# A change to a kernel

A Trainium2 kernel in Tile for eight cores. Each change is traced through the code before it is run; then its result is given, and at the end why.

## The inputs

From the reference program:

~~~python
kernel_name = 'mk_xattn_seq_d1_seqx_r2_03d48e'
~~~

The reference program's inputs, by name, type and shape, before any split over the cores:

~~~text
x: bfloat16 [4, 1024, 1024]
ctx_2048: bfloat16 [4, 1601, 1024]
mask_Bx1xSxS2_ff0: bfloat16 [4, 1, 1024, 1601]
L0_xattn_Wq: bfloat16 [1024, 1024]
L0_xattn_bq: bfloat16 [1024]
L0_xattn_Wk: bfloat16 [1024, 256]
L0_xattn_bk: bfloat16 [256]
L0_xattn_Wv: bfloat16 [1024, 256]
L0_xattn_bv: bfloat16 [256]
L0_xattn_Wo: bfloat16 [1024, 1024]
L0_xattn_bo: bfloat16 [1024]
L0_xattn_gamma: bfloat16 [1024]
L0_xattn_beta: bfloat16 [1024]
~~~

## The kernel

This version passes the check below.

~~~python
from contextlib import ExitStack
from concourse import bass, mybir
from concourse.libnrt import PhysicalAddress, logical_to_physical_core_id
from concourse.kernels.custom_comms.mesh import tile_mesh_allgather_device
from concourse.masks import make_identity
from concourse.replica_groups import get_dma_mask_from_physical
F32 = mybir.dt.float32
BF16 = mybir.dt.bfloat16
AF = mybir.ActivationFunctionType
ALU = mybir.AluOpType
P = 128
S = 1601
NS = 13
H = 1024
LB = 4
EPS = 1e-6
NARMS = 128
PB = 22
PB2 = 17
SCALE = 32 ** -0.5
RZ_LO, RZ_HI = 1e-30, 1e20
MASK_OFF, MASK_LO, MASK_HI = -300.0, -60.0, 20.0
def input_shard_spec():
    return {
        "x": (("core_a", "core_b"), "hbm", None),
        "ctx_2048": (("core_a", "core_b"), None, None),
        "mask_Bx1xSxS2_ff0": (("core_a", "core_b"), None, "hbm", None),
    }
def rows(s):
    return min(P, S - s * P)
def kernel(tc, ins, outs):
    nc = tc.nc
    x = ins["x"][0]
    ctx = ins["ctx_2048"][0]
    mask = ins["mask_Bx1xSxS2_ff0"][0, 0]
    wq, wk, wv, wo = (ins["L0_xattn_W" + c] for c in "qkvo")
    bq, bk, bv, bo = (ins["L0_xattn_b" + c] for c in "qkvo")
    gamma, beta = ins["L0_xattn_gamma"], ins["L0_xattn_beta"]
    out = outs[0]
    outer = ExitStack()
    es = ExitStack()
    with outer:
        const = outer.enter_context(tc.sbuf_pool(name="const", bufs=1))
        late = outer.enter_context(ExitStack())
        ec = es.enter_context
        outer.push(es)
        two = ec(tc.sbuf_pool(name="two", bufs=2))
        four = ec(tc.sbuf_pool(name="four", bufs=4))
        pp = ec(tc.sbuf_pool(name="pp", bufs=PB))
        ps_s = ec(tc.psum_pool(name="ps_s", bufs=3))
        ps_m = ec(tc.psum_pool(name="ps_m", bufs=1))
        x_sb = const.tile([P, LB, H], BF16, name="x_sb")
        wqp = const.tile([P, 2, 8, 4, P], BF16, name="wqp")
        wk_sb = const.tile([P, 8, 256], BF16, name="wk_sb")
        wv_sb = const.tile([P, 8, 256], BF16, name="wv_sb")
        brow = const.tile([10, P], BF16, name="brow")
        bvb = const.tile([P, 256], BF16, name="bvb")
        ctxT = const.tile([P, 8, NS * P], BF16, name="ctxT")
        KT = const.tile([P, 2, NS * P], BF16, name="KT")
        V = const.tile([P, NS, 8, 34], BF16, name="V")
        biasc = const.tile([P, 10], F32, name="biasc")
        mhalf = const.tile([P, 1], F32, name="mhalf")
        epst = const.tile([P, 1], F32, name="epst")
        rzall = const.tile([P, LB, 32], F32, name="rzall")
        mok = const.tile([P, 2, LB, 2], F32, name="mok")
        mcnt = const.tile([P, 3, LB, 2], F32, name="mcnt")
        ones = const.tile([P, 1], BF16, name="ones")
        warm = const.tile([P, 512], BF16, name="warm")
        flags = const.tile([1, 8, 16], F32, name="flags")
        ident = const.tile([P, P], BF16, name="ident")
        blocks = [(0, P), (P, P), (2 * P, P), (3 * P, 64), (3 * P + 64, 64)]
        NB = len(blocks)
        recv = [nc.dram_tensor(f"recv{i}", [8, n, H], BF16) for i, (_, n) in enumerate(blocks)]
        cc = ec(tc.collective(replica_groups=[list(range(8))], shared_outs=[r[:] for r in recv] + [flags[:]], sems=NB + 7))
        ec(tc.manual_schedule())
        early = ExitStack()
        outer.push(early)
        pp2 = early.enter_context(tc.sbuf_pool(name="pp2", bufs=PB2, side="right"))
        ps2 = ExitStack()
        outer.push(ps2)
        ps_x = [ps2.enter_context(tc.psum_pool(name="ps_x", bufs=1))]
        x_r = x.rearrange("(b p) h -> p b h", p=P)
        wq_r = wq[:, :].rearrange("(k p) n -> p k n", p=P)
        wk_r = wk[:, :].rearrange("(k p) n -> p k n", p=P)
        wv_r = wv[:, :].rearrange("(k p) n -> p k n", p=P)
        wo_r = wo[:, :].rearrange("(k p) n -> p k n", p=P)
        ld = nc.sync.dma_start
        ctx_nat = {}
        mask_nat = {}
        wq_st = {}
        def load_ctx(s):
            t = pp2.tile([P, H], BF16, name="q")
            ctx_nat[s] = t
            n = rows(s)
            ld(out=t[:n, :], in_=ctx[s * P : s * P + n, :])
        def load_mask(lb):
            t = two.tile([P, S], BF16, name="maskn")
            mask_nat[lb] = t
            ld(out=t[:], in_=mask[lb * P : (lb + 1) * P, :])
        def load_x(lb):
            ld(out=x_sb[:, lb, :], in_=x_r[:, lb, :])
        def load_wq(c, i):
            t = pp2.tile([P, H], BF16, name="q")
            wq_st[c, i] = t
            ld(out=t[:].rearrange("p (k n) -> p k n", k=2), in_=wq_r[:, 2 * i : 2 * i + 2, c * 512 : c * 512 + 512])
        def perm_wq(c, k, op):
            op(wqp[:, c, k].rearrange("p g (j d) -> p g j d", j=4), wq_st[c, k // 2][:, (k % 2) * 512 : (k % 2) * 512 + 512].rearrange("p (j g d) -> p g j d", j=4, g=4))
        ld(out=brow[0:4, :].rearrange("g (j d) -> g j d", j=4), in_=bq[0:512].rearrange("(j g d) -> g j d", j=4, g=4))
        ld(out=brow[4:8, :].rearrange("g (j d) -> g j d", j=4), in_=bq[512:1024].rearrange("(j g d) -> g j d", j=4, g=4))
        ld(out=brow[8:10, :], in_=bk[:].rearrange("(c n) -> c n", c=2))
        load_ctx(0)
        ld(out=wk_sb[:], in_=wk_r)
        load_x(0)
        for i in range(4):
            load_wq(0, i)
        load_ctx(1)
        load_mask(0)
        load_ctx(2)
        load_ctx(3)
        load_ctx(4)
        ld(out=bvb[:], in_=bv[None, :].to_broadcast([P, 256]))
        ld(out=wv_sb[:], in_=wv_r)
        for s in range(5, 9):
            load_ctx(s)
        load_x(1)
        for i in range(4):
            load_wq(1, i)
        nc.vector.memset(warm[:], 0.0)
        make_identity(nc, ident[:])
        nc.vector.memset(V[:, :, :, 32:33], 1.0)
        nc.vector.memset(mhalf[:], -0.5)
        nc.vector.memset(ones[:], 1.0)
        nc.vector.memset(epst[:], EPS)
        xT = {}
        QT = {}
        emT = {}
        onat = {}
        flip = [0]
        now = [-1]
        def misc(shape, dt):
            flip[0] ^= 1
            pool = ps_x[0] if ps_x and flip[0] else ps_m
            return pool.tile(shape, dt, name="m")
        def chunks(n, cost, fn):
            return [(cost, lambda i=i: fn(i)) for i in range(n)]
        def warmup(n):
            t = ps_s.tile([P, 2, 512], F32, name="s")
            for i in range(n):
                nc.tensor.matmul(t[:, i % 2, :], warm[:, 0:P], warm[:], start=True, stop=True)
        def bias_item():
            t = misc([P, 10], BF16)
            nc.tensor.transpose(t[:], brow[:], ident[:10, :10])
            nc.vector.tensor_copy(biasc[:], t[:])
        def xt_item(lb, op=nc.vector.tensor_copy):
            def f(i):
                t = misc([P, 8, P], BF16)
                for k in range(8):
                    nc.tensor.transpose(t[:, k, :], x_sb[:, lb, k * P : (k + 1) * P], ident[:])
                xT[lb] = four.tile([P, 8, P], BF16, name="xT")
                op(xT[lb][:], t[:])
            return chunks(1, 1024, f)
        def ct_item(s, op=nc.vector.tensor_copy):
            def f(i):
                n = rows(s)
                t = misc([P, 8, P], BF16)
                src = ctx_nat.pop(s)
                for k in range(8):
                    nc.tensor.transpose(t[:, k, :n], src[:n, k * P : (k + 1) * P], ident[:n, :n])
                op(ctxT[:, :, s * P : s * P + n], t[:, :, :n])
            return chunks(1, 1024, f)
        def q_item(lb, c):
            st = {}
            def f(i):
                if i == 0:
                    st["t"] = misc([P, 4, P], F32)
                t = st["t"]
                for k in (2 * i, 2 * i + 1):
                    for g in range(4):
                        nc.tensor.matmul(t[:, g, :], wqp[:, c, k, g, :], xT[lb][:, k, :], start=(g == 0 and k == 0), stop=(g == 3 and k == 7))
                if i == 3:
                    q = two.tile([P, 4, P], BF16, name="QT", bufs=3)
                    QT[lb, c] = q
                    nc.vector.tensor_tensor(q[:], t[:], biasc[:, 4 * c : 4 * c + 4, None].to_broadcast([P, 4, P]), ALU.add)
            return chunks(4, 1024, f)
        def qg_item(lb, c, g):
            def f(i):
                t = misc([P, P], F32)
                for k in range(8):
                    nc.tensor.matmul(t[:], wqp[:, c, k, g, :], xT[lb][:, k, :], start=k == 0, stop=k == 7)
                if g == 0:
                    QT[lb, c] = two.tile([P, 4, P], BF16, name="QT", bufs=3)
                nc.vector.tensor_scalar(QT[lb, c][:, g, :], t[:], biasc[:, 4 * c + g : 4 * c + g + 1], None, ALU.add)
            return chunks(1, 1024, f)
        def k_item(ss, c):
            st = {}
            def f(i):
                if i == 0:
                    st["t"] = misc([P, 4, P], F32)
                t = st["t"]
                s = ss[i]
                n = rows(s)
                for k in range(8):
                    nc.tensor.matmul(t[:, i, :n], wk_sb[:, k, c * P : (c + 1) * P], ctxT[:, k, s * P : s * P + n], start=(i == 0 and k == 0), stop=(i == len(ss) - 1 and k == 7))
                if i == len(ss) - 1:
                    w = sum(rows(a) for a in ss)
                    nc.vector.tensor_scalar(KT[:, c, ss[0] * P : ss[0] * P + w], t[:].rearrange("p a b -> p (a b)")[:, 0:w], biasc[:, 8 + c : 9 + c], None, ALU.add)
            return chunks(len(ss), 1024, f)
        v_done = {}
        def v_item(ss, c):
            st = {}
            def f(i):
                if i == 0:
                    st["t"] = misc([P, 4, P], F32)
                t = st["t"]
                s = ss[i]
                n = rows(s)
                for k in range(8):
                    nc.tensor.matmul(t[:n, i, :], ctxT[:, k, s * P : s * P + n], wv_sb[:, k, c * P : (c + 1) * P], start=(i == 0 and k == 0), stop=(i == len(ss) - 1 and k == 7))
                if i == len(ss) - 1:
                    m = len(ss)
                    nc.vector.tensor_tensor(
                        V[:n, ss[0] : ss[0] + m, 4 * c : 4 * c + 4, 0:32],
                        t[:n, 0:m, :].rearrange("p a (h d) -> p a h d", h=4),
                        bvb[:n, None, c * P : (c + 1) * P].to_broadcast([n, m, P]).rearrange("p a (h d) -> p a h d", h=4),
                        ALU.add,
                    )
                    v_done.update({(x, c): now[0] for x in ss})
            return chunks(len(ss), 1024, f)
        def m_item(lb, half):
            def f(i):
                if half == 0:
                    emT[lb] = four.tile([P, NS, P], BF16, name="emT")
                ss = list(range(0, 8)) if half == 0 else list(range(8, NS))
                t = misc([P, 8, P], BF16)
                for i, s in enumerate(ss):
                    n = rows(s)
                    nc.tensor.transpose(t[:n, i, :], mask_nat[lb][:, s * P : s * P + n], ident[:])
                if half == 0:
                    nc.scalar.activation(emT[lb][:, 0:8, :], t[:], AF.Exp)
                else:
                    nc.scalar.activation(emT[lb][:, 8:12, :], t[:, 0:4, :], AF.Exp)
                    nc.scalar.activation(emT[lb][:65, 12, :], t[:65, 4, :], AF.Exp)
            return chunks(1, 1024 if half == 0 else 640, f)
        def mask_range(lb, i):
            hf, kind = divmod(i, 3)
            m = mask_nat[lb][:, hf * 801 : min(S, hf * 801 + 801)]
            d = two.tile([P, 801], BF16, name="mscr", bufs=1)[:, 0 : min(801, S - hf * 801)]
            acc = mcnt[:, kind, lb, hf : hf + 1]
            if kind == 0:
                nc.vector.tensor_scalar(d, m, MASK_LO, 0.0, ALU.is_lt, ALU.add, accum_out=acc)
            elif kind == 1:
                nc.vector.tensor_scalar(d, m, MASK_OFF, 0.0, ALU.is_le, ALU.add, accum_out=acc)
            else:
                nc.vector.tensor_scalar(d, m, MASK_HI, 0.0, ALU.is_gt, ALU.add, accum_out=acc)
        def mask_ok():
            nc.vector.tensor_tensor(mok[:, 0], mcnt[:, 0], mcnt[:, 1], ALU.is_equal)
            nc.vector.tensor_scalar(mok[:, 1], mcnt[:, 2], 0.0, None, ALU.is_equal)
        phases = [(0, 0, 0, P), (1, 0, 0, P), (2, 0, 0, P), (3, 0, 0, P), (0, 1, 0, P), (1, 1, 0, P), (2, 1, 0, P), (3, 1, 0, 64), (3, 1, 64, 64)]
        steps = []
        for ph, (lb, c, l0, nl) in enumerate(phases):
            w = P // nl
            for s0 in range(0, NS, w):
                steps.append((ph, tuple(range(s0, min(NS, s0 + w)))))
        NT = len(steps)
        first = [min(t for t in range(NT) if steps[t][0] == ph) for ph in range(len(phases))]
        s_ps = {}
        p_sb = {}
        def scores(t):
            ph, ss = steps[t]
            lb, c, l0, nl = phases[ph]
            tl = [ps_s.tile([P, 2, 512], F32, name="s") for _ in range(2)]
            for i, s in enumerate(ss):
                n = rows(s)
                for j in range(4):
                    r = slice(32 * j, 32 * j + 32)
                    q = QT[lb, c][r, :, l0 : l0 + nl]
                    o = tl[j // 2][:n, j % 2, i * 4 * nl : (i + 1) * 4 * nl]
                    if nl == P:
                        q = q.rearrange("p g l -> p (g l)")
                    else:
                        o = o.rearrange("p (g l) -> p g l", g=4)
                    nc.tensor.matmul(o, KT[r, c, s * P : s * P + n], q, start=i == 0, stop=i == len(ss) - 1)
            s_ps[t] = tl
        def expo(t, h):
            ph, ss = steps[t]
            nl = phases[ph][3]
            n = rows(ss[0])
            w = len(ss) * 4 * nl
            pool = pp2 if (t < NS and h == 1) else pp
            p = pool.tile([P, 2, 512], BF16, name="q" if pool is pp2 else "p")
            p_sb[t, h] = p
            if w == 512:
                nc.scalar.activation(p[:n].rearrange("p a l -> p (a l)"), s_ps[t][h][:n].rearrange("p a l -> p (a l)"), AF.Exp, scale=SCALE)
            else:
                nc.scalar.activation(p[:n, :, 0:w], s_ps[t][h][:n, :, 0:w], AF.Exp, scale=SCALE)
        def on_pool(t, h):
            return h == 1 and t < NT - 8 and (t < 13 or t % 2 == 1)
        def mult(t, h):
            ph, ss = steps[t]
            lb, c, l0, nl = phases[ph]
            p = p_sb[t, h]
            eng = nc.gpsimd if on_pool(t, h) else nc.vector
            n = rows(ss[0])
            if nl == P:
                v = p[:n].rearrange("p a (g l) -> p (a g) l", l=P)
                eng.tensor_tensor(v, v, emT[lb][:n, ss[0], None, :].to_broadcast([n, 8, P]), ALU.mult)
            else:
                for i, s in enumerate(ss):
                    v = p[:n, :, i * 256 : i * 256 + 256].rearrange("p a (g l) -> p a g l", g=4)
                    eng.tensor_tensor(v, v, emT[lb][:n, s, None, None, l0 : l0 + nl].to_broadcast([n, 2, 4, nl]), ALU.mult)
        av_ps = {}
        av_done = {}
        def av_chunk(ph, h, t):
            lb, c, l0, nl = phases[ph]
            ss = steps[t][1]
            half = nl < P
            slot = (ph, 0) if half else (ph, h)
            opening = t == first[ph] and (h == 0 or not half)
            closing = ss[-1] == NS - 1 and (h == 1 or not half)
            if opening:
                av_ps[slot] = av_pool[0].tile([P, 8, 33], F32, name="m")
            a = av_ps[slot]
            p = p_sb.pop((t, h))
            pf = p[:].rearrange("p a l -> p (a l)")
            for si, s in enumerate(ss):
                n = rows(s)
                for i in range(4 if half else 8):
                    jj = i // 2 if half else i // 4
                    o = jj * 512 + si * 256 + (i % 2) * P if half else i * P
                    to = 4 * h + i if half else i
                    nc.tensor.matmul(
                        a[:, to, :],
                        pf[:n, o : o + P],
                        V[:n, s, 4 * c + 2 * h + jj, 0:33],
                        start=opening and si == 0 and i == 0,
                        stop=closing and si == len(ss) - 1 and i == (3 if half else 7),
                    )
            if closing:
                if half:
                    o = onat[lb, l0] = L["two"].tile([P, 8, 32], BF16, name="onh")[:]
                    rz = rzall[:, lb, 16 + l0 // 8 : 24 + l0 // 8, None]
                else:
                    if lb not in onat:
                        onat[lb] = four.tile([P, 32, 32], BF16, name="onat")
                    h0 = 16 * c + 8 * h
                    o = onat[lb][:, h0 : h0 + 8, :]
                    rz = rzall[:, lb, h0 : h0 + 8, None]
                nc.vector.reciprocal(rz, a[:, :, 32:33])
                nc.vector.tensor_tensor(o, a[:, :, 0:32], rz.to_broadcast([P, 8, 32]), ALU.mult)
                av_done[ph, 1 if half else h] = now[0]
        oT = {}
        yt = {}
        stt = {}
        L = {}
        def open_late():
            early.close()
            L["one"] = lp = late.enter_context(tc.sbuf_pool(name="late", bufs=1, side="right"))
            L["two"] = late.enter_context(tc.sbuf_pool(name="late2", bufs=2, side="right"))
            for nm, shape in (("wo", [P, 8, H]), ("bo", [P, H]), ("ga", [P, H]), ("be", [P, H])):
                L[nm] = lp.tile(shape, BF16, name="l_" + nm)
            ld(out=L["wo"][:], in_=wo_r)
            L["wop"] = lp.tile([P, 2, 2, H], BF16, name="l_wop")
            wo_p = wo[:, :].rearrange("(h jj gp g2 d) n -> h jj gp d g2 n", h=4, jj=2, gp=2, g2=2)
            for h in range(2):
                for jj in range(2):
                    for gp in range(2):
                        p0 = jj * 64 + gp * 32
                        ld(out=L["wop"][p0 : p0 + 32, h], in_=wo_p[2 + h, jj, gp])
            for nm, src in (("bo", bo), ("ga", gamma), ("be", beta)):
                ld(out=L[nm][:], in_=src[None, :].to_broadcast([P, H]))
        def ot_item(lb, k0, k1):
            def f(i):
                if lb not in oT:
                    oT[lb] = L["two"].tile([P, 8, P], BF16, name="oT")
                t = misc([P, 8, P], BF16)
                o = onat[lb][:].rearrange("p h d -> p (h d)")
                for k in range(k0, k1):
                    nc.tensor.transpose(t[:, k - k0, :], o[:, k * P : (k + 1) * P], ident[:])
                nc.vector.tensor_copy(oT[lb][:, k0:k1, :], t[:, 0 : k1 - k0, :])
            return chunks(1, 128 * (k1 - k0), f)
        def oth(key, t, op):
            oT[key] = L["two"].tile([P, 2, P], BF16, name="oTh")
            o = onat[key].rearrange("p h d -> p (h d)")
            for h in range(2):
                nc.tensor.transpose(t[:, h, :], o[:, h * P : (h + 1) * P], ident[:])
            op(oT[key][:], t[:, 0:2, :])
        def oth_item(key):
            return chunks(1, 256, lambda i: oth(key, misc([P, 8, P], BF16), nc.vector.tensor_copy))
        def oph_mm(o, key, h, hf, stop):
            for g2 in range(2):
                nc.tensor.matmul(o, oT[key][:, h, g2 * 64 : g2 * 64 + 64], L["wop"][:, h, g2, hf * 512 : hf * 512 + 512], start=False, stop=stop and g2 == 1)
        def xb_pre(lb):
            yt[lb] = two.tile([P, H], F32, name="yt", bufs=1)
            nc.gpsimd.tensor_tensor(yt[lb][:], x_sb[:, lb, :], L["bo"][:], ALU.add)
        def op_item(lb, hf):
            st = {}
            cs = slice(hf * 512, hf * 512 + 512)
            def f(i):
                if i == 0:
                    st["t"] = misc([P, 512], F32)
                t = st["t"]
                for k in (2 * i, 2 * i + 1):
                    nc.tensor.matmul(t[:], oT[lb][:, k, :], L["wo"][:, k, cs], start=k == 0, stop=k == 7)
                if i == 3:
                    if hf == 0:
                        stt[lb] = two.tile([P, 2, 6], F32, name="stt")
                    nc.vector.tensor_tensor(yt[lb][:, cs], t[:], yt[lb][:, cs], ALU.add)
                    nc.vector.bn_stats(stt[lb][:, hf, :], yt[lb][:, cs])
                    if hf == 1:
                        finish(lb, lb, P)
            return chunks(4, 1024, f)
        yc = {}
        def pre_item(hf):
            lb = LB - 1
            st = {}
            cs = slice(hf * 512, hf * 512 + 512)
            def f(i):
                if i == 0:
                    st["t"] = misc([P, 512], F32)
                t = st["t"]
                if i == 0:
                    nc.tensor.matmul(t[:], ident[:], x_sb[:, lb, cs], start=True, stop=False)
                    nc.tensor.matmul(t[:], ident[:], L["bo"][:, cs], start=False, stop=False)
                else:
                    for k in (2 * i - 2, 2 * i - 1):
                        nc.tensor.matmul(t[:], oT[lb][:, k, :], L["wo"][:, k, cs], start=False, stop=k == 3)
                if i == 2:
                    if hf == 0:
                        yc["hi"] = L["one"].tile([P, H], BF16, name="ychi")
                        yc["lo"] = L["one"].tile([P, H], BF16, name="yclo")
                    nc.vector.tensor_copy(yc["hi"][:, cs], t[:])
                    nc.vector.tensor_tensor(yc["lo"][:, cs], t[:], yc["hi"][:, cs], ALU.subtract)
            return chunks(3, 1024, f)
        def yc_add(o, l0, hf):
            cs = slice(hf * 512, hf * 512 + 512)
            nc.tensor.matmul(o, ident[:, l0 : l0 + 64], yc["hi"][:, cs], start=True, stop=False)
            nc.tensor.matmul(o, ident[:, l0 : l0 + 64], yc["lo"][:, cs], start=False, stop=False)
        def oph_item(l0, hf):
            key = (LB - 1, l0)
            st = {}
            cs = slice(hf * 512, hf * 512 + 512)
            def f(i):
                if i == 0:
                    st["t"] = misc([P, 512], F32)
                    yc_add(st["t"][:64], l0, hf)
                    return
                t = st["t"]
                oph_mm(t[:64], key, i - 1, hf, i == 2)
                if i == 2:
                    if hf == 0:
                        stt[key] = two.tile([P, 2, 6], F32, name="stt")
                        yt[key] = two.tile([P, H], F32, name="yt", bufs=1)
                    nc.vector.tensor_copy(yt[key][:64, cs], t[:64])
                    nc.vector.bn_stats(stt[key][:64, hf, :], yt[key][:64, cs])
                    if hf == 1:
                        finish(key, LB - 1, 64)
            return chunks(3, 1024, f)
        def moments(key, n):
            mv = two.tile([P, 2], F32, name="mv")
            nc.vector.bn_aggr(mv[:n], stt[key][:n].rearrange("p a b -> p (a b)"))
            ve = two.tile([P, 1], F32, name="ve")
            nc.vector.tensor_scalar(ve[:n], mv[:n, 1:2], EPS, None, ALU.add)
            rs = two.tile([P, 1], F32, name="rs")
            nc.gpsimd.tensor_tensor(rs[:n], ve[:n], mhalf[:n], ALU.pow)
            return mv, rs
        dveq = []
        def finish(key, blk, n):
            y = yt[key]
            ob = L["two"].tile([P, H], BF16, name="ob")
            st = {}
            def mom():
                st["m"] = moments(key, n)
            def center(cs):
                nc.vector.scalar_tensor_tensor(y[:n, cs], y[:n, cs], st["m"][0][:n, 0:1], L["ga"][:n, cs], ALU.subtract, ALU.mult)
            def shift(cs):
                nc.vector.scalar_tensor_tensor(ob[:n, cs], y[:n, cs], st["m"][1][:n, 0:1], L["be"][:n, cs], ALU.mult, ALU.add)
            dveq.append(mom)
            for f in (center, shift):
                for cs in (slice(0, 512), slice(512, 1024)):
                    dveq.append(lambda f=f, cs=cs: f(cs))
            dveq.append(lambda: gather(blk, ob))
        def gather(blk, ob):
            r0, n = blocks[blk]
            last = blk == NB - 1
            for arm in tc.SwitchCoreId([mybir.EngineType.Pool, mybir.EngineType.SP], n=NARMS):
                rank = arm.logical % 8
                first_id = arm.logical - rank
                phys = [logical_to_physical_core_id(first_id + r, arm.node_id_4, trn_type="TRN2") for r in range(8)]
                masks = [get_dma_mask_from_physical(phys[r], phys[0]) for r in range(8)]
                if rank == 0:
                    nc.sync.dma_start(out=out[0, r0 : r0 + n, :], in_=ob[:n])
                    if blk == 0:
                        cc.wait_entry_barrier(synchronizes=[recv[blk][:]])
                    if not last:
                        total = sum(bin(m).count("1") for m in masks[1:])
                        cc.wait_inc(cc.sems[blk], total, acquire=[recv[blk][:]])
                    for r in range(1, 8):
                        if last:
                            cc.wait_inc(cc.sems[blk + r - 1], bin(masks[r]).count("1"), acquire=[recv[blk][r]])
                        b = (r % 2) * 512 + r0
                        nc.sync.dma_start(out=out[r // 2, b : b + n, :], in_=recv[blk][r])
                else:
                    to = PhysicalAddress.from_phys(phys[0])
                    sem = cc.sems[blk + rank - 1 if last else blk]
                    cc.remote_dma(recv[blk][rank], ob[:n], remote_sem=sem, pid=to.pnc, routing_id=to.rid, dma_engine_mask=masks[rank])
        def true_max_path():
            with ExitStack() as fs:
                fe = fs.enter_context
                sb = fe(tc.sbuf_pool(name="f_sb", bufs=2))
                psa = fe(tc.psum_pool(name="f_psa", bufs=4))
                psb = fe(tc.psum_pool(name="f_psb", bufs=2))
                fe(tc.manual_schedule())
                mine = nc.dram_tensor("f_mine", [LB * P, H], BF16)
                every = nc.dram_tensor("f_every", [8 * LB * P, H], BF16)
                for lb in range(LB):
                    mk = sb.tile([P, S], BF16, name="mk")
                    nc.sync.dma_start(out=mk[:], in_=mask[lb * P : (lb + 1) * P, :])
                    t = psa.tile([P, 8, P], BF16, name="pa")
                    for k in range(8):
                        nc.tensor.transpose(t[:, k, :], x_sb[:, lb, k * P : (k + 1) * P], ident[:])
                    xt = sb.tile([P, 8, P], BF16, name="xt")
                    nc.vector.tensor_copy(xt[:], t[:])
                    on = sb.tile([P, 32, 32], BF16, name="on")
                    for c in range(2):
                        t = psa.tile([P, 4, P], F32, name="pa")
                        for g in range(4):
                            for k in range(8):
                                nc.tensor.matmul(t[:, g, :], wqp[:, c, k, g, :], xt[:, k, :], start=(g == 0 and k == 0), stop=(g == 3 and k == 7))
                        q = sb.tile([P, 4, P], BF16, name="q")
                        nc.vector.tensor_tensor(q[:], t[:], biasc[:, 4 * c : 4 * c + 4, None].to_broadcast([P, 4, P]), ALU.add)
                        for j in range(4):
                            for g in range(4):
                                r = slice(32 * j, 32 * j + 32)
                                sc = sb.tile([P, S], F32, name="sc")
                                for s0 in range(0, S, 512):
                                    n = min(512, S - s0)
                                    t = psa.tile([P, 512], F32, name="pa")
                                    nc.tensor.matmul(t[:, :n], q[r, g, :], KT[r, c, s0 : s0 + n], start=True, stop=True)
                                    nc.vector.scalar_tensor_tensor(sc[:, s0 : s0 + n], t[:, :n], SCALE, mk[:, s0 : s0 + n], ALU.mult, ALU.add)
                                top = sb.tile([P, 1], F32, name="top")
                                nc.vector.tensor_reduce(top[:], sc[:], mybir.AxisListType.X, ALU.max, negate=True)
                                pr = sb.tile([P, S], BF16, name="pr")
                                nc.scalar.activation(pr[:], sc[:], AF.Exp, bias=top[:])
                                pT = sb.tile([P, NS, P], BF16, name="pT")
                                for ss in (range(0, 8), range(8, NS)):
                                    t = psa.tile([P, 8, P], BF16, name="pa")
                                    for i, s in enumerate(ss):
                                        n = rows(s)
                                        nc.tensor.transpose(t[:n, i, :], pr[:, s * P : s * P + n], ident[:])
                                        nc.vector.tensor_copy(pT[:n, s, :], t[:n, i, :])
                                a = psb.tile([P, 33], F32, name="pb")
                                for s in range(NS):
                                    n = rows(s)
                                    nc.tensor.matmul(a[:], pT[:n, s, :], V[:n, s, 4 * c + j, 0:33], start=s == 0, stop=s == NS - 1)
                                rz = sb.tile([P, 1], F32, name="rz")
                                nc.vector.reciprocal(rz[:], a[:, 32:33])
                                nc.vector.tensor_scalar(on[:, 16 * c + 4 * j + g, :], a[:, 0:32], rz[:], None, ALU.mult)
                    t = psa.tile([P, 8, P], BF16, name="pa")
                    for k in range(8):
                        nc.tensor.transpose(t[:, k, :], on[:].rearrange("p h d -> p (h d)")[:, k * P : (k + 1) * P], ident[:])
                    ot = sb.tile([P, 8, P], BF16, name="ot")
                    nc.vector.tensor_copy(ot[:], t[:])
                    y = sb.tile([P, H], F32, name="y")
                    st = sb.tile([P, 2, 6], F32, name="st")
                    nc.vector.tensor_tensor(y[:], x_sb[:, lb, :], L["bo"][:], ALU.add)
                    for hf in range(2):
                        cs = slice(hf * 512, hf * 512 + 512)
                        t = psa.tile([P, 512], F32, name="pa")
                        for k in range(8):
                            nc.tensor.matmul(t[:], ot[:, k, :], L["wo"][:, k, cs], start=k == 0, stop=k == 7)
                        nc.vector.tensor_tensor(y[:, cs], t[:], y[:, cs], ALU.add)
                        nc.vector.bn_stats(st[:, hf, :], y[:, cs])
                    mv = sb.tile([P, 2], F32, name="mv")
                    nc.vector.bn_aggr(mv[:], st[:].rearrange("p a b -> p (a b)"))
                    rs = sb.tile([P, 1], F32, name="rs")
                    nc.vector.tensor_scalar(rs[:], mv[:, 1:2], EPS, None, ALU.add)
                    nc.gpsimd.tensor_tensor(rs[:], rs[:], mhalf[:], ALU.pow)
                    nc.vector.scalar_tensor_tensor(y[:], y[:], mv[:, 0:1], L["ga"][:], ALU.subtract, ALU.mult)
                    ob = sb.tile([P, H], BF16, name="ob")
                    nc.vector.scalar_tensor_tensor(ob[:], y[:], rs[:, 0:1], L["be"][:], ALU.mult, ALU.add)
                    nc.sync.dma_start(out=mine[lb * P : (lb + 1) * P, :], in_=ob[:])
                tile_mesh_allgather_device(tc, every[:], mine[:], replica_groups=[list(range(8))])
                nc.sync.dma_start(out=out[:, :, :].rearrange("b l h -> (b l) h"), in_=every[:])
        def send_flag():
            z = rzall[:].rearrange("p a h -> p (a h)")
            n = LB * 32
            okm = two.tile([P, 2 * n + 4 * LB], F32, name="yt", bufs=1)
            g = nc.gpsimd
            g.tensor_scalar(okm[:, 0:n], z, RZ_LO, None, ALU.is_ge)
            g.tensor_scalar(okm[:, n : 2 * n], z, RZ_HI, None, ALU.is_le)
            g.tensor_copy(okm[:, 2 * n : 2 * n + 4 * LB], mok[:].rearrange("p a b c -> p (a b c)"))
            ok = const.tile([P, 1], F32, name="ok")
            nc.vector.tensor_reduce(ok[:], okm[:], mybir.AxisListType.X, ALU.min)
            okb = const.tile([P, 1], BF16, name="okb")
            g.tensor_copy(okb[:], ok[:])
            t = ps_m.tile([1, 1], F32, name="m")
            nc.tensor.matmul(t[:], okb[:], ones[:], start=True, stop=True)
            mine = const.tile([1, 16], F32, name="mine")
            nc.scalar.copy(mine[:], t[:].to_broadcast([1, 16]))
            cc.remote_dma_broadcast_einops(flags[:], mine[:], remote_sem=cc.sems[NB + 6], repeat="R p f -> S p R f")
        def recv_flag():
            cc.wait_inc(cc.sems[NB + 6], 16, acquire=[flags[:]])
            low = const.tile([1, 1], F32, name="low")
            nc.vector.tensor_reduce(low[:], flags[:, :, 0], mybir.AxisListType.X, ALU.min)
            bad = const.tile([1, 1], mybir.dt.int32, name="bad")
            nc.gpsimd.tensor_scalar(bad[:], low[:], float(P), None, ALU.is_lt)
            return bad
        def run(item):
            for _, f in item:
                f()
        warmup(10)
        bias_item()
        run(ct_item(0))
        run(k_item([0], 0))
        run(xt_item(0))
        for k in range(8):
            perm_wq(0, k, nc.vector.tensor_copy if k % 2 == 0 else nc.scalar.copy)
        run(q_item(0, 0))
        scores(0)
        work = []
        def add(e, d, item, ready=None):
            work.append([e, d, item, ready])
        add(0, 0, ct_item(1))
        add(0, 0, k_item([1], 0))
        add(0, 0, ct_item(2))
        for t in range(11):
            add(t, t, k_item([t + 2], 0))
            if t + 3 < NS:
                add(t, t, ct_item(t + 3))
            if t == 4:
                add(t, t + 1, xt_item(1))
            if t in (5, 6, 8, 9):
                add(t, t + 1, qg_item(1, 0, (5, 6, 8, 9).index(t)))
            if t in (3, 7, 10):
                add(t, 99, v_item([(3, 7, 10).index(t)], 0))
        add(11, 12, m_item(1, 0))
        add(11, 13, m_item(1, 1))
        for ss in ((3, 4), (5, 6), (7, 8), (9, 10), (11,), (12,)):
            add(11, 99, v_item(ss, 0))
        add(16, 23, xt_item(2))
        add(17, 24, q_item(2, 0))
        add(22, 25, m_item(2, 0))
        add(22, 26, m_item(2, 1))
        quads = [(0, 1, 2, 3), (4, 5, 6, 7), (8, 9, 10, 11), (12,)]
        add(26, 40, k_item(quads[0], 1))
        add(27, 36, xt_item(3))
        add(27, 37, q_item(3, 0))
        add(27, 40, k_item(quads[1], 1))
        add(34, 38, m_item(3, 0))
        add(34, 39, m_item(3, 1))
        add(28, 45, k_item(quads[2], 1))
        add(28, 48, k_item(quads[3], 1))
        add(36, 50, q_item(0, 1))
        for q4 in quads:
            add(36, 62, v_item(q4, 1))
        add(54, 63, q_item(1, 1))
        def done(ph):
            return lambda: av_done.get((ph, 1), 999) < now[0]
        add(60, 76, q_item(2, 1))
        add(65, 999, ot_item(0, 0, 8), done(4))
        add(65, 999, op_item(0, 0), done(4))
        add(65, 999, op_item(0, 1), done(4))
        add(73, 89, q_item(3, 1))
        add(74, 999, ot_item(3, 0, 4))
        add(74, 999, pre_item(0))
        add(74, 999, pre_item(1))
        for ph, lb in ((5, 1), (6, 2)):
            add(first[ph + 1], 999, ot_item(lb, 0, 8), done(ph))
            add(first[ph + 1], 999, op_item(lb, 0), done(ph))
            add(first[ph + 1], 999, op_item(lb, 1), done(ph))
        add(first[8], 999, oth_item((3, 0)), done(7))
        add(first[8], 999, oph_item(0, 0), lambda: done(7)() and not dveq)
        add(first[8], 999, oph_item(0, 1), done(7))
        av = []
        for ph in range(9):
            mine = [t for t in range(NT) if steps[t][0] == ph]
            if phases[ph][3] == P:
                av += [(ph, h, t) for h in range(2) for t in mine]
            else:
                av += [(ph, h, t) for t in mine for h in range(2)]
        side = {}
        def at(t, f, *a):
            side.setdefault(t, []).append((f, a))
        for s in range(9, NS):
            at(s - 8, load_ctx, s)
        for i in range(6):
            at(12 + i, mask_range, 0, i)
        at(4, load_mask, 1)
        for i in range(8):
            at(14 + i, perm_wq, 1, i, nc.vector.tensor_copy)
        at(12, load_x, 2)
        at(12, load_x, 3)
        for i in range(6):
            at(21 + i, mask_range, 1, i)
        at(18, load_mask, 2)
        for i in range(6):
            at(31 + i, mask_range, 2, i)
        at(28, load_mask, 3)
        for i in range(6):
            at(44 + i, mask_range, 3, i)
        at(51, mask_ok)
        for t, lb in ((63, 0), (77, 1), (90, 2)):
            at(t, xb_pre, lb)
        av_pool = []
        AV_START = 12
        def v_ok(a, t):
            return v_done.get((steps[a[2]][1][-1], phases[a[0]][1]), 999) < t
        def av_ready(a, t):
            ph, h, ta = a
            lag = 4 if on_pool(ta, h) else 3
            if t >= NT - 6:
                lag = 2
            return t >= AV_START and ta + lag <= t and v_ok(a, t) and (ta != first[ph] or (phases[ph][3] < P and h == 1) or max(av_done.values(), default=-1) < t)
        def run_av(t, n):
            used = 0
            while av and n > 0 and av_ready(av[0], t):
                if not av_pool:
                    ps2.close()
                    ps_x.clear()
                    av_pool.append(ec(tc.psum_pool(name="ps_a", bufs=1)))
                av_chunk(*av.pop(0))
                used += 264
                n -= 1
            return used
        def step_work(t, budget):
            now[0] = t
            for f, a in side.get(t, ()):
                f(*a)
            ended = 0
            for _ in range(2 if t >= first[7] else 1):
                if dveq:
                    dveq.pop(0)()
            backlog = len(p_sb)
            left = budget - run_av(t, 2 if backlog < 18 else 3 if backlog < 26 else 4)
            while work:
                e, d, item, ready = work[0]
                late_ = any(w[1] <= t for w in work)
                if not late_ and (e > t or left < 512 or (ready and not ready()) or ended >= (3 if ps_x else 1)):
                    break
                c, f = item.pop(0)
                f()
                left -= c
                if not item:
                    work.pop(0)
                    ended += 1
            if left > 264:
                run_av(t, int(left // 264))
        def p_room(t, h):
            cap = PB - 1
            while sum(1 for k in p_sb if not (k[0] < NS and k[1] == 1)) >= cap and not (t < NS and h == 1):
                if av and v_ok(av[0], 998):
                    if not av_pool:
                        run_av(t, 1)
                    else:
                        av_chunk(*av.pop(0))
                else:
                    run(work.pop(0)[2])
        for t in range(NT):
            if t == 40:
                open_late()
            p_room(t, 0)
            expo(t, 0)
            if t > 0:
                mult(t - 1, 1)
            step_work(t, 2200)
            if t + 1 < NT:
                scores(t + 1)
            p_room(t, 1)
            expo(t, 1)
            if t == 0:
                run(m_item(0, 0))
                run(m_item(0, 1))
            mult(t, 0)
        mult(NT - 1, 1)
        lb = LB - 1
        key = (lb, 64)
        while work or dveq:
            while dveq:
                dveq.pop(0)()
            if work:
                run(work.pop(0)[2])
        sq = two.tile([P, 1], F32, name="sq")
        nc.scalar.activation(sq[:], epst[:], AF.Sqrt)
        yp = ps_s.tile([P, 2, 512], F32, name="s")
        for hf in range(2):
            yc_add(yp[:64, hf, :], 64, hf)
        while av:
            av_chunk(*av.pop(0))
        oth(key, ps_s.tile([P, 8, P], BF16, name="s"), nc.scalar.copy)
        stt[key] = two.tile([P, 2, 6], F32, name="stt")
        for hf in range(2):
            for h in range(2):
                oph_mm(yp[:64, hf, :], key, h, hf, h == 1)
            nc.vector.bn_stats(stt[key][:64, hf, :], yp[:64, hf, :])
        mv = two.tile([P, 2], F32, name="mv")
        nc.vector.bn_aggr(mv[:64], stt[key][:64].rearrange("p a b -> p (a b)"))
        sd = two.tile([P, 1], F32, name="sd")
        nc.scalar.activation(sd[:64], mv[:64, 1:2], AF.Sqrt, bias=epst[:64])
        rs = two.tile([P, 1], F32, name="rs")
        nc.vector.reciprocal(rs[:64], sd[:64])
        nm = two.tile([P, 1], F32, name="nm")
        nc.vector.scalar_tensor_tensor(nm[:64], mv[:64, 0:1], -1.0, rs[:64], ALU.mult, ALU.mult)
        ob = L["two"].tile([P, H], BF16, name="ob")
        nn = L["two"].tile([P, H], BF16, name="oT")
        y = two.tile([P, H], F32, name="yt", bufs=1)
        A, B, C = slice(0, 448), slice(448, 768), slice(768, 1024)
        yf = yp[:64].rearrange("p a b -> p (a b)")
        nc.scalar.activation(nn[:64, C], yf[:, C], AF.Identity, scale=rs[:64, 0:1], bias=nm[:64, 0:1])
        nc.scalar.activation(nn[:64, 512:768], yf[:, 512:768], AF.Identity, scale=rs[:64, 0:1], bias=nm[:64, 0:1])
        nc.scalar.activation(nn[:64, 448:512], yf[:, 448:512], AF.Identity, scale=rs[:64, 0:1], bias=nm[:64, 0:1])
        nc.gpsimd.tensor_tensor(nn[:64, C], nn[:64, C], L["ga"][:64, C], ALU.mult)
        nc.gpsimd.tensor_tensor(ob[:64, C], nn[:64, C], L["be"][:64, C], ALU.add)
        nc.vector.scalar_tensor_tensor(y[:64, A], yf[:, A], mv[:64, 0:1], L["ga"][:64, A], ALU.subtract, ALU.mult)
        nc.vector.scalar_tensor_tensor(ob[:64, A], y[:64, A], rs[:64, 0:1], L["be"][:64, A], ALU.mult, ALU.add)
        nc.vector.tensor_tensor(nn[:64, B], nn[:64, B], L["ga"][:64, B], ALU.mult)
        nc.vector.tensor_tensor(ob[:64, B], nn[:64, B], L["be"][:64, B], ALU.add)
        gather(NB - 1, ob)
        send_flag()
        bad = recv_flag()
        es.close()
        unsafe = nc.values_load(bad[0:1, 0:1], min_val=0, max_val=1, skip_runtime_bounds_check_because="the comparison yields 0 or 1")
        with tc.If(unsafe != 0):
            true_max_path()
~~~

## The check

Each version is built for the chip and then run in the instruction-level simulator with its race detector on. The run must end, and the outputs must be finite and agree with the reference within bounds. A version can fail by a data race, a semaphore race, a deadlock, NaN or inf, wrong values, a read of memory that it has not written, or a refusal by the build. The simulator fills memory that was never written with NaN and refuses most reads of bytes that still belong to an earlier tile. Tile gives a tile its slot at its first write; tiles of one tag take their slots in the order in which the code first writes them, while other ready work may be reordered; a deadlock over slots is found when the kernel is built.

## Change 1, to the kernel above

~~~diff
--- before.py
+++ after.py
@@ -65,7 +65,7 @@
         mok = const.tile([P, 2, LB, 2], F32, name="mok")
         mcnt = const.tile([P, 3, LB, 2], F32, name="mcnt")
         ones = const.tile([P, 1], BF16, name="ones")
-        warm = const.tile([P, 512], BF16, name="warm")
+        okm = const.tile([P, 2 * LB * 32 + 4 * LB], F32, name="okm")
         flags = const.tile([1, 8, 16], F32, name="flags")
         ident = const.tile([P, P], BF16, name="ident")
         blocks = [(0, P), (P, P), (2 * P, P), (3 * P, 64), (3 * P + 64, 64)]
@@ -125,7 +125,8 @@
         load_x(1)
         for i in range(4):
             load_wq(1, i)
-        nc.vector.memset(warm[:], 0.0)
+        warm = pp.tile([P, 2, 512], BF16, name="p")[:, 0, :]
+        nc.vector.memset(warm, 0.0)
         make_identity(nc, ident[:])
         nc.vector.memset(V[:, :, :, 32:33], 1.0)
         nc.vector.memset(mhalf[:], -0.5)
@@ -146,7 +147,7 @@
         def warmup(n):
             t = ps_s.tile([P, 2, 512], F32, name="s")
             for i in range(n):
-                nc.tensor.matmul(t[:, i % 2, :], warm[:, 0:P], warm[:], start=True, stop=True)
+                nc.tensor.matmul(t[:, i % 2, :], warm[:, 0:P], warm, start=True, stop=True)
         def bias_item():
             t = misc([P, 10], BF16)
             nc.tensor.transpose(t[:], brow[:], ident[:10, :10])
@@ -581,29 +582,41 @@
                     nc.sync.dma_start(out=mine[lb * P : (lb + 1) * P, :], in_=ob[:])
                 tile_mesh_allgather_device(tc, every[:], mine[:], replica_groups=[list(range(8))])
                 nc.sync.dma_start(out=out[:, :, :].rearrange("b l h -> (b l) h"), in_=every[:])
+        NZ = LB * 32
+        fl = {}
+        def check_z(c0, c1):
+            z = rzall[:].rearrange("p a h -> p (a h)")[:, c0:c1]
+            nc.gpsimd.tensor_scalar(okm[:, c0:c1], z, RZ_LO, None, ALU.is_ge)
+            nc.gpsimd.tensor_scalar(okm[:, NZ + c0 : NZ + c1], z, RZ_HI, None, ALU.is_le)
+        def check_early():
+            check_z(0, NZ - 16)
+            nc.gpsimd.tensor_copy(okm[:, 2 * NZ :], mok[:].rearrange("p a b c -> p (a b c)"))
+            okr = okm[:, 0 : 2 * NZ].rearrange("p (a z) -> p a z", a=2)
+            ok = const.tile([P, 2], F32, name="oke")
+            fl["ok"] = ok
+            nc.vector.tensor_reduce(ok[:, 0:1], okr[:, :, 0 : NZ - 16], mybir.AxisListType.XY, ALU.min)
+            nc.vector.tensor_reduce(ok[:, 1:2], okm[:, 2 * NZ :], mybir.AxisListType.X, ALU.min)
+        def check_last():
+            check_z(NZ - 16, NZ)
+            okr = okm[:, 0 : 2 * NZ].rearrange("p (a z) -> p a z", a=2)
+            okl = const.tile([P, 1], F32, name="okl")
+            nc.vector.tensor_reduce(okl[:], okr[:, :, NZ - 16 : NZ], mybir.AxisListType.XY, ALU.min)
+            nc.vector.tensor_tensor(okl[:], okl[:], fl["ok"][:, 0:1], ALU.mult)
+            okb = const.tile([P, 1], BF16, name="okb")
+            nc.vector.tensor_tensor(okb[:], okl[:], fl["ok"][:, 1:2], ALU.mult)
+            fl["okb"] = okb
         def send_flag():
-            z = rzall[:].rearrange("p a h -> p (a h)")
-            n = LB * 32
-            okm = two.tile([P, 2 * n + 4 * LB], F32, name="yt", bufs=1)
-            g = nc.gpsimd
-            g.tensor_scalar(okm[:, 0:n], z, RZ_LO, None, ALU.is_ge)
-            g.tensor_scalar(okm[:, n : 2 * n], z, RZ_HI, None, ALU.is_le)
-            g.tensor_copy(okm[:, 2 * n : 2 * n + 4 * LB], mok[:].rearrange("p a b c -> p (a b c)"))
-            ok = const.tile([P, 1], F32, name="ok")
-            nc.vector.tensor_reduce(ok[:], okm[:], mybir.AxisListType.X, ALU.min)
-            okb = const.tile([P, 1], BF16, name="okb")
-            g.tensor_copy(okb[:], ok[:])
             t = ps_m.tile([1, 1], F32, name="m")
-            nc.tensor.matmul(t[:], okb[:], ones[:], start=True, stop=True)
+            nc.tensor.matmul(t[:], fl["okb"][:], ones[:], start=True, stop=True)
             mine = const.tile([1, 16], F32, name="mine")
-            nc.scalar.copy(mine[:], t[:].to_broadcast([1, 16]))
+            nc.vector.tensor_copy(mine[:], t[:].to_broadcast([1, 16]))
             cc.remote_dma_broadcast_einops(flags[:], mine[:], remote_sem=cc.sems[NB + 6], repeat="R p f -> S p R f")
         def recv_flag():
             cc.wait_inc(cc.sems[NB + 6], 16, acquire=[flags[:]])
             low = const.tile([1, 1], F32, name="low")
             nc.vector.tensor_reduce(low[:], flags[:, :, 0], mybir.AxisListType.X, ALU.min)
             bad = const.tile([1, 1], mybir.dt.int32, name="bad")
-            nc.gpsimd.tensor_scalar(bad[:], low[:], float(P), None, ALU.is_lt)
+            nc.vector.tensor_scalar(bad[:], low[:], float(P), None, ALU.is_lt)
             return bad
         def run(item):
             for _, f in item:
@@ -699,6 +712,7 @@
         for i in range(6):
             at(44 + i, mask_range, 3, i)
         at(51, mask_ok)
+        at(NT - 4, check_early)
         for t, lb in ((63, 0), (77, 1), (90, 2)):
             at(t, xb_pre, lb)
         av_pool = []
@@ -731,7 +745,7 @@
                 if dveq:
                     dveq.pop(0)()
             backlog = len(p_sb)
-            left = budget - run_av(t, 2 if backlog < 18 else 3 if backlog < 26 else 4)
+            left = budget - run_av(t, 7 if t >= first[6] else 2 if backlog < 18 else 3 if backlog < 26 else 4)
             while work:
                 e, d, item, ready = work[0]
                 late_ = any(w[1] <= t for w in work)
@@ -781,17 +795,18 @@
                 run(work.pop(0)[2])
         sq = two.tile([P, 1], F32, name="sq")
         nc.scalar.activation(sq[:], epst[:], AF.Sqrt)
-        yp = ps_s.tile([P, 2, 512], F32, name="s")
-        for hf in range(2):
-            yc_add(yp[:64, hf, :], 64, hf)
+        yp = [ps_s.tile([P, 2, 512], F32, name="s")[:64, 0, :]]
+        yc_add(yp[0], 64, 0)
         while av:
             av_chunk(*av.pop(0))
+        yp.append(ps_s.tile([P, 2, 512], F32, name="s")[:64, 0, :])
+        yc_add(yp[1], 64, 1)
         oth(key, ps_s.tile([P, 8, P], BF16, name="s"), nc.scalar.copy)
         stt[key] = two.tile([P, 2, 6], F32, name="stt")
         for hf in range(2):
             for h in range(2):
-                oph_mm(yp[:64, hf, :], key, h, hf, h == 1)
-            nc.vector.bn_stats(stt[key][:64, hf, :], yp[:64, hf, :])
+                oph_mm(yp[hf], key, h, hf, h == 1)
+            nc.vector.bn_stats(stt[key][:64, hf, :], yp[hf])
         mv = two.tile([P, 2], F32, name="mv")
         nc.vector.bn_aggr(mv[:64], stt[key][:64].rearrange("p a b -> p (a b)"))
         sd = two.tile([P, 1], F32, name="sd")
@@ -803,21 +818,20 @@
         ob = L["two"].tile([P, H], BF16, name="ob")
         nn = L["two"].tile([P, H], BF16, name="oT")
         y = two.tile([P, H], F32, name="yt", bufs=1)
-        A, B, C = slice(0, 448), slice(448, 768), slice(768, 1024)
-        yf = yp[:64].rearrange("p a b -> p (a b)")
-        nc.scalar.activation(nn[:64, C], yf[:, C], AF.Identity, scale=rs[:64, 0:1], bias=nm[:64, 0:1])
-        nc.scalar.activation(nn[:64, 512:768], yf[:, 512:768], AF.Identity, scale=rs[:64, 0:1], bias=nm[:64, 0:1])
-        nc.scalar.activation(nn[:64, 448:512], yf[:, 448:512], AF.Identity, scale=rs[:64, 0:1], bias=nm[:64, 0:1])
+        A, B, C = slice(0, 512), slice(512, 768), slice(768, 1024)
+        nc.scalar.activation(nn[:64, C], yp[1][:, 256:512], AF.Identity, scale=rs[:64, 0:1], bias=nm[:64, 0:1])
+        nc.scalar.activation(nn[:64, B], yp[1][:, 0:256], AF.Identity, scale=rs[:64, 0:1], bias=nm[:64, 0:1])
         nc.gpsimd.tensor_tensor(nn[:64, C], nn[:64, C], L["ga"][:64, C], ALU.mult)
         nc.gpsimd.tensor_tensor(ob[:64, C], nn[:64, C], L["be"][:64, C], ALU.add)
-        nc.vector.scalar_tensor_tensor(y[:64, A], yf[:, A], mv[:64, 0:1], L["ga"][:64, A], ALU.subtract, ALU.mult)
+        nc.vector.scalar_tensor_tensor(y[:64, A], yp[0], mv[:64, 0:1], L["ga"][:64, A], ALU.subtract, ALU.mult)
         nc.vector.scalar_tensor_tensor(ob[:64, A], y[:64, A], rs[:64, 0:1], L["be"][:64, A], ALU.mult, ALU.add)
         nc.vector.tensor_tensor(nn[:64, B], nn[:64, B], L["ga"][:64, B], ALU.mult)
         nc.vector.tensor_tensor(ob[:64, B], nn[:64, B], L["be"][:64, B], ALU.add)
+        check_last()
         gather(NB - 1, ob)
         send_flag()
         bad = recv_flag()
         es.close()
         unsafe = nc.values_load(bad[0:1, 0:1], min_val=0, max_val=1, skip_runtime_bounds_check_because="the comparison yields 0 or 1")
-        with tc.If(unsafe != 0):
+        with tc.If(unsafe != 0, preferred_fallthrough_block=False):
             true_max_path()
~~~

### Trace

1. Hunks in order.
   - `const` loses `warm` (1024 B per partition) and gains `okm` (272 fp32, 1088 B).
   - `warm` becomes half of a `pp` tile, tag "p"; the warm-up matmul takes it as an AP.
   - The safety check splits into `check_z`, `check_early` and `check_last`, with new `const` tiles `oke` and `okl`. `send_flag` and `recv_flag` move small ops to the vector engine.
   - `check_early` is attached to step NT-4.
   - `run_av` gets 7 chunks from `first[6]`.
   - The tail's `yp` becomes two "s" tiles, one bank each, allocated around the AV drain. A/B/C become 0:512, 512:768, 768:1024.
   - `check_last` goes before the last `gather`; `tc.If` gains `preferred_fallthrough_block=False`.

2. `warm`. The memset writes `[:, 0, :]` of the first "p" tile. The matmuls read `warm[:, 0:P]` and `warm`, both inside those 512 columns. No later read exists, so the slot is released after ten matmuls, before `p_room`'s cap of 21 could need all 22 slots. Closed by `warmup(10)` being the only user.

3. Space, in bytes per partition with 32-byte padding.
   - `const`: large tiles 73888 (`x_sb` through `V`, with `brow` and `bvb`), small ones 832, `flags` and `ident` 768, `okm` 1088, late tiles `oke`, `okl`, `okb`, `mine`, `low`, `bad` 224; together 76800.
   - `two`: 6464 + 3072 + 1632 + 4096 + 128 + 384 = 15776. `four`: 8192 + 13312 + 8192 = 29696. `pp`: 45056.
   - Right side: `pp2` is 34816 at first; later `late` 34816 plus `late2` 10240 is 45056.
   - The later peak is 212384. The Trainium skill's SBUF page gives about 208 KiB usable, 212992. It fits by a few hundred bytes; growth is 96. The fallback opens its pools after `es.close()`, with far more room.

4. Step numbers. Phases 0 to 6 have 13 steps each (91). Phases 7 and 8 pair their row blocks, 7 steps each. NT = 105, `first[6]` = 78, `first[7]` = 91, `first[8]` = 98. `check_early` is at 101.

5. Does `check_early` read reciprocals not yet written? Columns 0 to 111 of `rzall` are lb 0 to 2 whole and lb 3, heads 0 to 15, thus phases 0 to 6. The last is phase 6, h=1. Phase 6 h=0 ends with ta=90, lag 3, at step 93. The opening of h=1 needs `max(av_done.values()) < t`, so step 94: 7 chunks, `left` = 352, one extra chunk. Step 95 takes the other 5 and closes. That is six steps before 101; even a backlog of 20 tiles at step 78 drains at 7 per step. Side work runs at the head of step 101, after those reciprocals in program order, so Tile orders the read. `mok` is written at 51. Closed.

6. `check_last` reads columns 112 to 127: `16 + l0 // 8` gives 16:24 for phase 7 and 24:32 for phase 8. Phase 7's are written in the step loop and phase 8's by `while av: av_chunk(...)`, both above it. `okm` halves: [0:112] and [112:128], [128:240] and [240:256], then [256:272] from the 16 values of `mok`. All parts are written by the two `check_z` calls and the copy before their reduces. The minima are 0 or 1, and products of them equal the old minimum. Closed.

7. Can the new AV pace break the single "yt" slot? `xb_pre(2)` at step 90 writes on GpSimd and waits for `yt[1]`'s last reader, `shift`, which needs the `pow` that `moments` issues on the same in-order GpSimd. If `mom` for lb 1 came after the side work of step 90, the queue would lock. So the pace must be run by hand.
   - Estimate with the AV queue caught up in the 50s: phase 4 closes at 69, `ot_item(0)` at 70, `op_item(0, ...)` at 71 to 74, `mom` at 75, before `xb_pre(1)` at 77.
   - `q_item(3, 1)` takes 75 and 76, `ot_item(3, 0, 4)` 77, `pre_item(0)` 78 and 79, two chunks of `pre_item(1)` 80.
   - Step 81 now spends 7 chunks, 1848, leaving 352: no work chunk, one extra AV. Step 82: 5 chunks, `left` 880, `pre_item(1)` ends, phase 5 closes.
   - `done(5)` holds at 83: `ot_item(1)`; then `op_item(1, 0)` at 84 and 85, `op_item(1, 1)` at 86 and 87; `mom` at 88.
   
   The old pace gives `av_done` at 83 and `mom` at 89, so the change moves it one step earlier. The shifts at 91 need no GpSimd op issued after step 90. Closed for this pace.

8. Lb 2 onward. `done(6)` holds at 96: `ot_item(2)`; op items at 97 to 101. Phase 7 closes at 99, since lag is 2 from step 99. Thus `onat[3, 0]` exists before `oth_item` can run, also in the tail loop. `oph_item(0, 0)` waits for `not dveq`, so its "yt" comes after lb 2's readers. `check_early` on GpSimd at 101 depends only on earlier DVE work, and its DVE reduces wait only on GpSimd ops already queued. No cycle.

9. PSUM tail. `ps_s` has 3 slots of two banks. Live: `yp[0]`, `yp[1]` and `oth`'s tile, exactly three. Their slots were last read by `expo` of the final steps, already issued. `yp[0]`'s group stays open across the AV drain; the PSUM page says `first_mm` clears bits only over its own bank and quadrants, and `ps_a` and `yp[1]` are other banks. `oph_mm` continues with `start=False`. Closed.

10. The tail columns. `yp[1][:, 256:512]` is 768:1024 = C and `[:, 0:256]` is 512:768 = B; A is `yp[0]`, 512 wide, matching `y[:64, A]` and `ga`. `ob` is written over A, B and C, all 1024 columns, before `gather`. ScalarE writes `nn` B and C before the vector and GpSimd reads. ScalarE reads the bank of `yp[1]`, VectorE that of `yp[0]`; the earlier `bn_stats` are ordered through `rs`. Closed.

11. Operands. `send_flag`'s copy moves to VectorE, which may read PSUM. GpSimd touches only SBUF (`rzall`, `mok`, `okm`). The compare in `recv_flag` yields 0 or 1 into int32. The semaphores and wait counts stay: 16 on `cc.sems[NB + 6]`. The printed lines do not show how `tc.If` treats the new keyword; it names only block placement.

12. Weighing. The riskiest new access is the read of phase 6's reciprocals at step 101, closed by the opening test and 7 chunks per step giving step 95. Next is the "yt" cycle, where the pace gains a step. No fault was followed to a failure; the forecast is a pass. The residual is the narrow SBUF margin and the untraced early AV backlog.

Verdict before the run: it passes the check (chance of passing: 87 in 100).

### Result

The version passed the check.

## Why change 1 passed

A near version deadlocked:

~~~text
concourse.bass_interp.DeadlockException: Deadlock detected!
Tile q_186 (needed by I-187, InstMemset from kernel.py::129) is waiting for a slot of tag 'q' (without tag= or offset=, a tile's tag is its name) of pool 'pp2' (bufs=17); all of that tag's slots are held by q_145, q_149, q_151, q_153, q_155, q_157, q_161, q_163, q_165, q_169, q_171, q_173, q_175, q_178, q_180, q_182, q_184.
If the tiles on a line above must be live at the same time, raise bufs= for their tag or give some of them another tag.
Core 0, ins I-192, InstMemset from kernel.py::131 deadlocked waiting for instruction I-187, InstMemset from kernel.py::129 to start in instruction I-192
[cut]
~~~

From that version to this one:

~~~diff
--- before.py
+++ after.py
@@ -126,5 +126,5 @@
         for i in range(4):
             load_wq(1, i)
-        warm = pp2.tile([P, H], BF16, name="q")[:, 0:512]
+        warm = pp.tile([P, 2, 512], BF16, name="p")[:, 0, :]
         nc.vector.memset(warm, 0.0)
         make_identity(nc, ident[:])
~~~

The place most likely to break is the first write of `warm`, and the rule comes from the stated check and the message: a tile gets its slot at its first write.

Before that memset the code writes 17 "q" tiles: `load_ctx(0)`, four `load_wq(0, i)`, `load_ctx(1)` to `load_ctx(4)`, `load_ctx(5)` to `load_ctx(8)`, four `load_wq(1, i)` (1 + 4 + 4 + 4 + 4). That is `PB2 = 17`, every slot of `pp2`. The near version's `pp2.tile([P, H], BF16, name="q")` made `warm` the eighteenth: the message shows `q_186`, needed by I-187, facing 17 holders, and I-192, the later memset of `V`, behind it.

No holder could be freed. Under `tc.manual_schedule()` each engine issues its instructions in the order of the code: context tiles are read by transposes issued after `warmup(10)`, which reads `warm`, and they need `ident`; each query-weight tile is read by a `perm_wq` copy on the vector engine, later in the code than the memset of `warm`. The message names the slot and I-192; the rest of this cycle is read from the code.

`warm = pp.tile([P, 2, 512], BF16, name="p")[:, 0, :]` takes the first of 22 slots of a pool nothing has written yet. After the ten matmuls it is free again, and `p_room` holds live `pp` tiles to `PB - 1`. The near version produced no outputs to compare: a deadlock over slots is found when the kernel is built.

On a chip. No chip run of this version is shown, and a pass in the simulator leaves that open.

The trace in hindsight. The forecast was right. Step 2 decided the place where the near version breaks, but only in part: it closed on the slot's release ("released after ten matmuls") and never counted whether a slot is free at the first write, nor that `pp2` was already full with 17 tiles. Recounting: 76800 and 212384 bytes, a few hundred spare, NT = 105, closing steps 95 and 99, and op items at 97 to 101 all hold.

Step 7 rests on an estimate, "caught up in the 50s", and step 11 leaves `preferred_fallthrough_block` to unseen builder code. The pass settles, for the checker, the "yt" slot order, the SBUF fit and that keyword being accepted.

To carry over. When a scratch tile moves into a shared tag, count the tiles of that tag first written before it whose last read or write is still to come; if they fill `bufs`, check whether at least one of them can reach that last access without waiting behind the scratch tile's own write or user; if none can, the build deadlocks.
